# A change to a kernel

A Trainium2 kernel in Tile for eight cores. Each change is traced through the code before it is run; then its result is given, and at the end why.

## The reference

~~~python
import numpy as np
import jax
import jax.numpy as jnp
def _softmax(x, axis=-1):
    return jax.nn.softmax(x, axis=axis)
def _gelu(x):
    return jax.nn.gelu(x, approximate=True)
def _silu(x):
    return jax.nn.silu(x)
def _sigmoid(x):
    return jax.nn.sigmoid(x)
def _layernorm(x, axis=-1, eps=1e-05):
    m = jnp.mean(x, axis=axis, keepdims=True)
    v = jnp.var(x, axis=axis, keepdims=True)
    return (x - m) / jnp.sqrt(v + eps)
def _scatter_add(tgt, idx, src, axis=0):
    return tgt.at[idx].add(src)
def _segment_sum(src, seg, n):
    return jax.ops.segment_sum(src, seg, n)
kernel_name = 'mk_seq_preln_d1_jaxref_r8_780300'
def setup_float32(seed: int=0):
    np.random.seed(seed)
    _w = jnp.asarray
    def _L0_attn_setup():
        import jax, jax.numpy as jnp
        import numpy as np
        NUM_HEADS = 16
        def _l2_normalize_complex(z):
            n = jnp.sqrt(jnp.sum(jnp.abs(z) ** 2, axis=-1, keepdims=True))
            return z / n
        key = jax.random.key(0)
        k1, k2, k3, k4 = jax.random.split(key, 4)
        B, S, D = (4, 512, 256)
        scale = 1.0 / np.sqrt(D)
        return {'x': jax.random.normal(k1, (B, S, D), dtype=jnp.float32), 'W_q': jax.random.normal(k2, (D, D), dtype=jnp.float32) * scale, 'W_kv': jax.random.normal(k3, (D, D), dtype=jnp.float32) * scale, 'W_o': jax.random.normal(k4, (D, D), dtype=jnp.float32) * scale}
    _L0_attn_in = _L0_attn_setup()
    def _L0_ffn_setup():
        import jax, jax.numpy as jnp
        import numpy as np
        B_, S, D = (2, 256, 256)
        F_ = 1024
        R = 16
        H = 16
        HD = D // H
        MOD_SCALE = 0.1
        EPS = 1e-06
        def _rmsnorm(x, w):
            v = jnp.mean(x * x, axis=-1, keepdims=True)
            return x * jax.lax.rsqrt(v + EPS) * w
        def _attention(x, Wq, Wk, Wv, Wo):
            b, s, d = x.shape
            q = (x @ Wq.T).reshape(b, s, H, HD)
            k = (x @ Wk.T).reshape(b, s, H, HD)
            v = (x @ Wv.T).reshape(b, s, H, HD)
            scores = jnp.einsum('bqhd,bkhd->bhqk', q, k) / np.sqrt(HD).astype(np.float32)
            causal = jnp.tril(jnp.ones((s, s), bool))
            scores = jnp.where(causal, scores, jnp.finfo(scores.dtype).min)
            probs = jax.nn.softmax(scores, axis=-1)
            out = jnp.einsum('bhqk,bkhd->bqhd', probs, v).reshape(b, s, d)
            return out @ Wo.T
        key = jax.random.key(0)
        ks = jax.random.split(key, 12)
        sd = 0.02
        return {'hidden_states': jax.random.normal(ks[0], (B_, S, D), jnp.float32), 'ln1_w': jnp.ones((D,), jnp.float32), 'ln2_w': jnp.ones((D,), jnp.float32), 'Wq': jax.random.normal(ks[1], (D, D), jnp.float32) * sd, 'Wk': jax.random.normal(ks[2], (D, D), jnp.float32) * sd, 'Wv': jax.random.normal(ks[3], (D, D), jnp.float32) * sd, 'Wo': jax.random.normal(ks[4], (D, D), jnp.float32) * sd, 'A': jax.random.normal(ks[5], (D, R), jnp.float32) * (0.01 / np.sqrt(D)), 'B': jax.random.normal(ks[6], (R, F_), jnp.float32) * (0.01 / np.sqrt(R)), 'W_in_base': jax.random.normal(ks[7], (F_, D), jnp.float32) * sd, 'W_up_base': jax.random.normal(ks[8], (F_, D), jnp.float32) * sd, 'W_down': jax.random.normal(ks[9], (D, F_), jnp.float32) * sd}
    _L0_ffn_in = _L0_ffn_setup()
    _d = {'L0_attn_x': _L0_attn_in['x'], 'L0_attn_W_q': _L0_attn_in['W_q'], 'L0_attn_W_kv': _L0_attn_in['W_kv'], 'L0_attn_W_o': _L0_attn_in['W_o'], 'L0_ffn_ln1_w': _L0_ffn_in['ln1_w'], 'L0_ffn_ln2_w': _L0_ffn_in['ln2_w'], 'L0_ffn_Wq': _L0_ffn_in['Wq'], 'L0_ffn_Wk': _L0_ffn_in['Wk'], 'L0_ffn_Wv': _L0_ffn_in['Wv'], 'L0_ffn_Wo': _L0_ffn_in['Wo'], 'L0_ffn_A': _L0_ffn_in['A'], 'L0_ffn_B': _L0_ffn_in['B'], 'L0_ffn_W_in_base': _L0_ffn_in['W_in_base'], 'L0_ffn_W_up_base': _L0_ffn_in['W_up_base'], 'L0_ffn_W_down': _L0_ffn_in['W_down']}
    _x0 = _d['L0_attn_x']
    _d['L0_attn_x'] = jax.random.normal(jax.random.fold_in(jax.random.key(0), 1), (1, 1024, 256), dtype=_x0.dtype)
    del _x0
    return _d
def reference_float32(L0_attn_x, L0_attn_W_q, L0_attn_W_kv, L0_attn_W_o, L0_ffn_ln1_w, L0_ffn_ln2_w, L0_ffn_Wq, L0_ffn_Wk, L0_ffn_Wv, L0_ffn_Wo, L0_ffn_A, L0_ffn_B, L0_ffn_W_in_base, L0_ffn_W_up_base, L0_ffn_W_down):
    def _L0_attn_ref(x, W_q, W_kv, W_o):
        import jax, jax.numpy as jnp
        import numpy as np
        NUM_HEADS = 16
        def _l2_normalize_complex(z):
            n = jnp.sqrt(jnp.sum(jnp.abs(z) ** 2, axis=-1, keepdims=True))
            return z / n
        B, S, D = x.shape
        H = NUM_HEADS
        hd = D // H
        q = (x @ W_q.T).reshape(B, S, H, hd)
        kv = (x @ W_kv.T).reshape(B, S, H, hd)
        qf = jnp.fft.fft(q, axis=-1)
        kvf = jnp.fft.fft(kv, axis=-1)
        qf = _l2_normalize_complex(qf)
        kvf = _l2_normalize_complex(kvf)
        kvf = jnp.cumsum(kvf, axis=1)
        qv = qf * kvf
        values_hat = jnp.fft.ifft(qv, axis=-1).real.astype(x.dtype)
        values_hat = values_hat.reshape(B, S, D)
        return values_hat @ W_o.T
    def _L0_ffn_ref(hidden_states, ln1_w, ln2_w, Wq, Wk, Wv, Wo, A, B, W_in_base, W_up_base, W_down):
        import jax, jax.numpy as jnp
        import numpy as np
        B_, S, D = (2, 256, 256)
        F_ = 1024
        R = 16
        H = 16
        HD = D // H
        MOD_SCALE = 0.1
        EPS = 1e-06
        def _rmsnorm(x, w):
            v = jnp.mean(x * x, axis=-1, keepdims=True)
            return x * jax.lax.rsqrt(v + EPS) * w
        def _attention(x, Wq, Wk, Wv, Wo):
            b, s, d = x.shape
            q = (x @ Wq.T).reshape(b, s, H, HD)
            k = (x @ Wk.T).reshape(b, s, H, HD)
            v = (x @ Wv.T).reshape(b, s, H, HD)
            scores = jnp.einsum('bqhd,bkhd->bhqk', q, k) / np.sqrt(HD).astype(np.float32)
            causal = jnp.tril(jnp.ones((s, s), bool))
            scores = jnp.where(causal, scores, jnp.finfo(scores.dtype).min)
            probs = jax.nn.softmax(scores, axis=-1)
            out = jnp.einsum('bhqk,bkhd->bqhd', probs, v).reshape(b, s, d)
            return out @ Wo.T
        residual = hidden_states
        x = _rmsnorm(hidden_states, ln1_w)
        attn = _attention(x, Wq, Wk, Wv, Wo)
        mod = MOD_SCALE * jnp.tanh(attn @ A)
        h = _rmsnorm(residual, ln2_w)
        gate_pre = h @ W_in_base.T + mod * (h @ A) @ B
        gate = jax.nn.silu(gate_pre)
        up = h @ W_up_base.T
        mlp_out = gate * up @ W_down.T
        return residual + mlp_out
    x = L0_attn_x
    x = x + _L0_attn_ref(_layernorm(x, axis=-1), L0_attn_W_q, L0_attn_W_kv, L0_attn_W_o)
    x = x + _L0_ffn_ref(_layernorm(x, axis=-1), L0_ffn_ln1_w, L0_ffn_ln2_w, L0_ffn_Wq, L0_ffn_Wk, L0_ffn_Wv, L0_ffn_Wo, L0_ffn_A, L0_ffn_B, L0_ffn_W_in_base, L0_ffn_W_up_base, L0_ffn_W_down)
    return x
_drawn_inputs = setup_float32
def setup_float32(seed=0):
    import zlib
    import numpy as np
    out = dict(_drawn_inputs(seed))
    spreads = {'L0_ffn_ln1_w': (1.0, 0.6), 'L0_ffn_ln2_w': (1.0, 0.6)}
    factors = {'L0_ffn_Wq': 64.0,
     'L0_ffn_Wk': 64.0,
     'L0_ffn_Wv': 64.0,
     'L0_ffn_Wo': 64.0,
     'L0_ffn_A': 64.0,
     'L0_ffn_B': 64.0,
     'L0_ffn_W_in_base': 3.098,
     'L0_ffn_W_up_base': 3.048,
     'L0_ffn_W_down': 3.063}
    for name, (base, spread) in spreads.items():
        noise = np.random.default_rng([zlib.crc32(name.encode()), seed]).standard_normal(out[name].shape)
        drawn = base * np.exp(spread * noise) if base else spread * noise
        out[name] = jnp.asarray(drawn.astype(out[name].dtype))
    for name, factor in factors.items():
        out[name] = (out[name] * factor).astype(out[name].dtype)
    return out
def setup_inputs():
    return {k: jnp.asarray(v).astype(jnp.bfloat16) for k, v in setup_float32(0).items()}
def reference(**inputs):
    out = reference_float32(**{k: v.astype(jnp.float32) for k, v in inputs.items()})
    return jax.tree.map(lambda v: v.astype(jnp.bfloat16), out)
~~~

## The kernel

This version passes the check below.

~~~python
import numpy as np
import ml_dtypes
from concourse import mybir
import concourse.bass as bass
from concourse.replica_groups import CoreAddress, get_dma_mask_from_physical, logical_to_physical_core_id
AF = mybir.ActivationFunctionType
AL = mybir.AluOpType
AX = mybir.AxisListType
BF = mybir.dt.bfloat16
F32 = mybir.dt.float32
EN = mybir.EngineType
NEG = -1.0e30
ONES2 = 1.0019378662109375
ALL8 = ("core_a", "core_b", "hbm")
PLAN = '''
N00*3 N01 N00 N01*2 N00 N01 N00 N01*2 N11 R00 N11 R01 N11*2 M01 R11 M00 N10 E00a N10*3 S000 S010 S000 S010 S000 S010
S000 S010 R10 S000 S010 S000 S010 S000 S010 N20 X000 N20*3 X010 R20 M10 N21 E10a N21*3 S110 S101 S110 S101 S110 S101
R21 S110 S101 S111 S101*2 S111 N30 S111 X110 S111*3 P00 N30*3 X101 R30 M20 X111 S100 N31 S100*3 N31 E20a N31*2 X100
R31 S210 N40 S210*3 S211 N40 S211 N40*2 S211 X210 S211 S201 S211 S201*4 P01 P10 R40 X211 M30 N41 S200*3 E30a S200
N41*2 X201 N41 S311*2 R41 N50 S311*2 X200 N50*2 S300 N51 S300*3 N51 X311 N51 P21 P20 R50 X300 M40 N60 S310*3 N60
S310 N60 E40a S301 N61 S301*3 X310 N61*2 S400*4 P11 R60 X301 M50 X400 T00 S410 S401 S410 S401*2 S410*2 T01 E50d X401
X410 S411*3 M60 W00d S500 S510 S500 S510 S500 S510 E60a S500 S510 S500 S510 S500 S510 U10 X411 X500 P31 P41 S600
S610 S600 S610 S600 S610 S600 S610 S600 S610 P30 P40 U11 X600 n0 T10 T11 P51 P50 P61 W10a P60 U00 n1 U01 V10d V00a
'''.split()
def input_shard_spec():
    return {"L0_attn_x": (None, ALL8, None)}
def _constants():
    j = np.arange(8)
    d = np.arange(16)
    c = np.cos(2 * np.pi * np.outer(d, j) / 16)
    s = np.sin(2 * np.pi * np.outer(d, j) / 16)
    alt = (-1.0) ** d
    dre, dim = c / 4.0, -s / 4.0
    dim[:, 0] = alt / 4.0
    ga1, ga2, gb = c / 8.0, -c / 8.0, -s / 8.0
    ga1[:, 0] = 1.0 / 16
    ga2[:, 0] = alt / 16
    gb[:, 0] = 0.0
    e8 = np.eye(8)
    dft = np.concatenate([np.kron(e8, dre), np.kron(e8, dim)], 1)
    inv = np.concatenate([np.kron(e8, ga1), np.kron(e8, ga2), np.kron(e8, gb)], 1)
    w = np.array([1.0] + [2.0] * 7)
    ss = np.kron(np.eye(16), np.outer(w, np.ones(8)))
    ident = np.eye(128)
    i = np.arange(128)
    mask = np.where(i[None, :] <= i[:, None], 0.0, NEG)
    def halves(m):
        h = m.reshape(2, 64, 128).transpose(1, 0, 2).reshape(64, 256)
        return np.concatenate([h, h], 0)
    idh, mkh = halves(ident), halves(mask)
    for p in (63, 127):
        idh[p, 128:192], idh[p, 192:256] = 1.0, 0.0
        mkh[p, 192:256] = NEG
    bdm = (i[:, None] // 16 == np.arange(8)[None, :]).astype(float)
    crit = np.concatenate([dft, ident, ss], 1)
    rest = np.concatenate([inv, idh, mkh, bdm], 1)
    cen = np.concatenate([np.eye(256) - 1.0 / 256, np.full((256, 1), 1.0 / 256)], 1)
    sgn = np.concatenate([np.full((256,), -1.0), [1.0]])
    cen = np.concatenate([cen[:128], cen[128:], np.broadcast_to(sgn, (128, 257))], 1)
    before = (np.arange(8)[None, :] < np.arange(8)[:, None]).astype(np.float32)
    before = np.ascontiguousarray(np.broadcast_to(before[:, None, :], (8, 128, 8)))
    return crit.astype(ml_dtypes.bfloat16), rest.astype(ml_dtypes.bfloat16), cen.astype(ml_dtypes.bfloat16), before
def kernel(tc, ins, outs):
    nc = tc.nc
    out = outs[0]
    crit_np, rest_np, cen_np, before_np = _constants()
    crit_d = nc.inline_tensor(crit_np, name="c_crit")
    rest_d = nc.inline_tensor(rest_np, name="c_rest")
    cen_d = nc.inline_tensor(cen_np, name="c_cen")
    before_d = nc.inline_tensor(before_np, name="c_before")
    groups = [list(range(8))]
    mm = nc.tensor.matmul
    with tc.sbuf_pool(name="sb", bufs=1) as sb, tc.psum_pool(name="ps", bufs=1) as ps:
        uid = [0]
        def psum(tag, shape, dt=F32):
            uid[0] += 1
            return ps.tile(shape, dt, name=f"{tag}{uid[0]}", tag=tag, bufs={"nat": 2, "st": 3, "o": 1}[tag])
        def act(o, i, func, **kw):
            nc.scalar.activation(out=o, in_=i, func=func, **kw)
        def evac(eng, o, i):
            if eng == "a":
                act(o, i, AF.Copy)
            else:
                nc.vector.tensor_copy(out=o, in_=i)
        def sbt(name, shape, dt=BF):
            return sb.tile(shape, dt, name=name)
        x_sb = sbt("x_sb", [128, 256])
        crit = sbt("crit", [128, 384])
        rest = sbt("rest", [128, 712])
        cen = sbt("cen", [128, 771])
        wq1 = sbt("wq1", [128, 2, 256])
        wkv1 = sbt("wkv1", [128, 2, 256])
        wo1 = sbt("wo1", [128, 2, 256])
        before = sbt("before", [128, 8], F32)
        lnw = sbt("lnw", [128, 4])
        lnf = sbt("lnf", [128, 4], F32)
        wqk = sbt("wqk", [128, 4, 256])
        wv = sbt("wv", [128, 2, 256])
        woa = sbt("woa", [128, 2, 256])
        amat = sbt("amat", [128, 2, 16])
        bmat = sbt("bmat", [16, 1024])
        win = sbt("win", [128, 8, 256])
        wup = sbt("wup", [128, 8, 256])
        wdn = sbt("wdn", [128, 2, 1024])
        tot_all = sbt("tot_all", [128, 8, 2], F32)
        qk = sbt("qk", [128, 2, 8, 128])
        vall = sbt("vall", [128, 8, 34])
        mod_all = sbt("mod_all", [128, 8, 16])
        out_all = sbt("out_all", [128, 8, 256])
        wz = sbt("wz", [128, 128])
        eps = sbt("eps", [128, 2], F32)
        ones = sbt("ones", [128, 128], F32)
        mxt = [sbt(f"mxt{i}", [128, 3, 128]) for i in range(3)]
        dft, ident, ssw = crit[:, 0:128], crit[:, 128:256], crit[:, 256:384]
        inv = rest[:, 0:192]
        idh = rest[:, 192:448].rearrange("p (a b) -> p a b", a=2)
        mkh = rest[:, 448:704].rearrange("p (a b) -> p a b", a=2)
        bdm = rest[:, 704:712]
        order = tc.manual_schedule(engines={EN.PE, EN.Activation, EN.DVE, EN.Pool, EN.SP})
        coll = tc.collective(
            replica_groups=groups,
            shared_outs=[tot_all[:], qk[:], vall[:], mod_all[:], out_all[:]],
            sems=7,
        )
        with order:
            nc.scalar.preload_act_table_set("natural_log_exp_and_others")
            nc.sync.dma_start(out=x_sb[:], in_=ins["L0_attn_x"][0, :, :])
            nc.sync.dma_start(out=crit[:], in_=crit_d[:, :])
            nc.sync.dma_start(out=wkv1[:], in_=ins["L0_attn_W_kv"][:, :].rearrange("(b p) i -> p b i", p=128))
            nc.sync.dma_start(out=wq1[:], in_=ins["L0_attn_W_q"][:, :].rearrange("(b p) i -> p b i", p=128))
            nc.sync.dma_start(out=wo1[:], in_=ins["L0_attn_W_o"][:, :].rearrange("(b p) i -> p b i", p=128))
            nc.sync.dma_start(out=cen[:], in_=cen_d[:, :])
            nc.sync.dma_start(out=rest[:], in_=rest_d[:, :])
            nc.vector.memset(wz[:].bitcast(F32), 0.0)
            nc.vector.memset(eps[:, 0:1], 1e-5)
            nc.vector.memset(eps[:, 1:2], 1e-11)
            nc.vector.memset(qk[:, 0].rearrange("p a b -> p (a b)").bitcast(F32), 0.0)
            nc.gpsimd.memset(qk[:, 1].rearrange("p a b -> p (a b)").bitcast(F32), ONES2)
            nc.gpsimd.memset(vall[:].rearrange("p a b -> p (a b)").bitcast(F32), ONES2)
            for t in mxt:
                nc.gpsimd.memset(t[:].rearrange("p a b -> p (a b)").bitcast(F32), 0.0)
            nc.vector.memset(ones[:], 1.0)
            for n, key in enumerate(("L0_ffn_Wq", "L0_ffn_Wk")):
                nc.sync.dma_start(out=wqk[:, 2 * n:2 * n + 2, :], in_=ins[key][:, :].rearrange("(b p) i -> p b i", p=128))
            nc.sync.dma_start(out=wv[:], in_=ins["L0_ffn_Wv"][:, :].rearrange("(b p) i -> p b i", p=128))
            nc.sync.dma_start(out=woa[:], in_=ins["L0_ffn_Wo"][:, :].rearrange("(b p) i -> p b i", p=128))
            pid = nc.sync.partition_id()
            nc.sync.dma_start(out=before[:], in_=before_d[bass.ds(pid, 1), :, :].rearrange("a p r -> (a p) r"))
            src = ins["L0_ffn_W_in_base"][:, :].rearrange("(b p) i -> p b i", p=128)
            for h in range(2):
                nc.sync.dma_start(out=win[:, 2 * h:2 * h + 2, :], in_=src[:, 2 * h:2 * h + 2, :])
            nc.gpsimd.dma_start(out=amat[:], in_=ins["L0_ffn_A"][:, :].rearrange("(b p) i -> p b i", p=128))
            with nc.allow_non_contiguous_dma(reason="small strided parameter loads"):
                nc.gpsimd.dma_start(out=lnw[:, 0:2], in_=ins["L0_ffn_ln1_w"][:].rearrange("(b p) -> p b", p=128))
                nc.gpsimd.dma_start(out=lnw[:, 2:4], in_=ins["L0_ffn_ln2_w"][:].rearrange("(b p) -> p b", p=128))
        with coll as cc, tc.manual_schedule(engines={EN.PE, EN.Activation, EN.DVE, EN.Pool, EN.SP}):
            st6 = sbt("st6", [128, 6], F32)
            mv = sbt("mv", [128, 2], F32)
            rs = sbt("rs", [128, 1], F32)
            xl = sbt("xl", [128, 256])
            nc.vector.bn_stats(out=st6[:], in_=x_sb[:])
            nc.vector.bn_aggr(out=mv[:], in_=st6[:])
            act(rs[:], mv[:, 1:2], AF.Ln, bias=eps[:, 0:1])
            act(rs[:], rs[:], AF.Exp, scale=-0.5)
            nc.vector.tensor_scalar(out=xl[:], in0=x_sb[:], scalar1=mv[:, 0:1], scalar2=rs[:], op0=AL.subtract, op1=AL.mult)
            dmean = sbt("dmean", [128, 2, 128])
            nc.gpsimd.tensor_scalar(out=dmean[:, 0], in0=ident, scalar1=mv[:, 0:1], scalar2=None, op0=AL.mult)
            dm32 = sbt("dm32", [128, 128], F32)
            nc.gpsimd.tensor_scalar(out=dm32[:], in0=ident, scalar1=mv[:, 0:1], scalar2=None, op0=AL.mult)
            nc.gpsimd.tensor_tensor(out=dmean[:, 1], in0=dm32[:], in1=dmean[:, 0], op=AL.subtract)
            wf = sbt("wf", [128, 2, 2, 2, 128])
            xt = sbt("xt", [128, 2, 128])
            ob = psum("o", [128, 512])
            def warm(n, dst=None):
                d = psum("st", [128, 128])[:] if dst is None else dst
                for _ in range(n):
                    mm(d, lhsT=wz[:], rhs=wz[:], start=True, stop=True)
            def fold(n, w):
                for ib in range(2):
                    p = psum("st", [128, 2, 128])
                    for o in range(2):
                        mm(p[:, :, 64 * o:64 * o + 64], lhsT=w[:, o, ib * 128:(ib + 1) * 128],
                           rhs=dft.rearrange("p (c f) -> p c f", c=2), start=True, stop=True)
                    evac("ad"[ib], wf[:, n, ib], p[:])
            def spectra(n):
                p = psum("nat", [128, 2, 128])[:]
                for c in range(2):
                    for ib in range(2):
                        mm(p[:, c, :], lhsT=wf[:, n, ib, c, :], rhs=xt[:, ib, :], start=ib == 0, stop=ib == 1)
                sq = sbt(f"sq{n}", [128, 2, 128])
                act(sq[:], p, AF.Square)
                return p, sq
            def norms(n, sq):
                s_p = psum("st", [128, 128])
                for c in range(2):
                    mm(s_p[:], lhsT=ssw, rhs=sq[:, c], start=c == 0, stop=c == 1)
                r = sbt(f"rn{n}", [128, 128], F32)
                act(r[:], s_p[:], AF.Ln)
                act(r[:], r[:], AF.Exp, scale=-0.5)
                return r
            warm(22)
            fold(0, wkv1)
            xt_p = psum("nat", [128, 2, 128], BF)
            for b in range(2):
                nc.tensor.transpose(xt_p[:, b, :], xl[:, b * 128:(b + 1) * 128], ident)
            nc.vector.tensor_copy(out=xt[:], in_=xt_p[:])
            fold(1, wq1)
            spk, sqk = spectra(0)
            spq, sqq = spectra(1)
            wot = sbt("wot", [128, 2, 257])
            def wotr(vb):
                p = psum("st", [128, 257])
                for o in range(2):
                    mm(p[:], lhsT=wo1[:, o, vb * 128:(vb + 1) * 128], rhs=cen[:, 257 * o:257 * o + 257], start=o == 0, stop=o == 1)
                nc.vector.tensor_copy(out=wot[:, vb], in_=p[:])
            wotr(0)
            rk = norms(0, sqk)
            wotr(1)
            wof = sbt("wof", [128, 3, 257])
            def wofold(m):
                p = psum("st", [128, 257])
                for vb in range(2):
                    mm(p[64 * vb:64 * vb + 64, :], lhsT=inv[:, 64 * m:64 * m + 64], rhs=wot[:, vb, :], start=True, stop=True)
                return p
            rq = norms(1, sqq)
            kn = sbt("kn", [128, 2, 128], F32)
            tot = sbt("tot", [128, 2], F32)
            for c in range(2):
                nc.vector.tensor_tensor_reduce(out=kn[:, c, :], in0=spk[:, c, :], in1=rk[:], scale=1.0, scalar=0.0,
                                               op0=AL.mult, op1=AL.add, accum_out=tot[:, c:c + 1])
            cc.remote_dma_broadcast_einops(tot_all[:], tot[:], remote_sem=cc.sems[0], repeat="R p c -> S p R c")
            cc.wait_inc(cc.sems[0], 16, acquire=[tot_all[:]])
            nc.gpsimd.tensor_copy(out=lnf[:], in_=lnw[:])
            nc.gpsimd.dma_start(out=bmat[:], in_=ins["L0_ffn_B"][:, :])
            nc.vector.memset(win[0:1, 4, 0:1], 0.0)
            src = ins["L0_ffn_W_in_base"][:, :].rearrange("(b p) i -> p b i", p=128)
            for h in range(2, 4):
                nc.sync.dma_start(out=win[:, 2 * h:2 * h + 2, :], in_=src[:, 2 * h:2 * h + 2, :])
            src = ins["L0_ffn_W_up_base"][:, :].rearrange("(b p) i -> p b i", p=128)
            for h in range(4):
                nc.sync.dma_start(out=wup[:, 2 * h:2 * h + 2, :], in_=src[:, 2 * h:2 * h + 2, :])
            src = ins["L0_ffn_W_down"][:, :].rearrange("(b p) i -> p b i", p=128)
            for b in range(2):
                for h in range(2):
                    nc.sync.dma_start(out=wdn[:, b, 512 * h:512 * h + 512], in_=src[:, b, 512 * h:512 * h + 512])
            w0 = wofold(0)
            act(wof[:, 0], w0[:], AF.Copy)
            w1 = wofold(1)
            act(wof[:, 1], w1[:], AF.Copy)
            w2 = wofold(2)
            act(wof[:, 2], w2[:], AF.Copy)
            x1_p = ob[:, 0:257]
            for z in range(2):
                mm(x1_p, lhsT=dmean[:, z], rhs=cen[:, 514:771], start=z == 0, stop=False)
            mm(x1_p[:, 0:256], lhsT=ident, rhs=x_sb[:], start=False, stop=False)
            qn = sbt("qn", [128, 2, 128], F32)
            kc = sbt("kc", [128, 2, 128], F32)
            def scan(c):
                nc.vector.tensor_tensor_scan(out=kc[:, c, :], data0=ones[:], data1=kn[:, c, :], initial=0.0, op0=AL.mult, op1=AL.add)
            scan(0)
            nc.vector.tensor_tensor(out=qn[:], in0=spq, in1=rq[:, None, :].to_broadcast([128, 2, 128]), op=AL.mult)
            scan(1)
            m_p = psum("st", [128, 2, 16])
            for vb in range(2):
                for o in range(2):
                    mm(m_p[:, vb, :], lhsT=woa[:, o, vb * 128:(vb + 1) * 128], rhs=amat[:, o, :], start=o == 0, stop=o == 1)
            m_sb = sbt("m_sb", [128, 2, 16])
            act(m_sb[:], m_p[:], AF.Copy)
            bd = sbt("bd", [128, 2, 8, 16])
            for vb in range(2):
                nc.gpsimd.tensor_tensor(out=bd[:, vb], in0=m_sb[:, vb:vb + 1, :].to_broadcast([128, 8, 16]),
                                        in1=bdm[:, :, None].to_broadcast([128, 8, 16]), op=AL.mult)
            wqkt = sbt("wqkt", [128, 2, 2, 2, 128])
            for n in range(2):
                tp = psum("st", [128, 2, 256], BF)
                for ib in range(2):
                    for vb in range(2):
                        nc.tensor.transpose(tp[:, ib, vb * 128:(vb + 1) * 128], wqk[:, 2 * n + vb, ib * 128:(ib + 1) * 128], ident)
                for ib in range(2):
                    evac("a", wqkt[:, n, ib].rearrange("p b (s d) -> p b s d", s=8), tp[:, ib].rearrange("p (s b d) -> p b s d", s=8, b=2))
            wint = sbt("wint", [128, 2, 1024])
            wupt = sbt("wupt", [128, 2, 1024])
            wdnt = sbt("wdnt", [128, 8, 256])
            def wtr(dst, src, ib, hf, eng, tag="st", at=0):
                tp = psum(tag, [128, 4, 128], BF) if isinstance(tag, str) else tag[:, 4 * at:4 * at + 4]
                for f in range(4):
                    nc.tensor.transpose(tp[:, f, :], src[:, 4 * hf + f, ib * 128:(ib + 1) * 128], ident)
                pair = dst[:, ib, 512 * hf:512 * hf + 512].rearrange("p (f c) -> p f c", f=4), tp[:, 0:4]
                if eng:
                    evac(eng, *pair)
                return pair
            w10 = wtr(wint, win, 1, 0, None)
            pm = sbt("pm", [128, 2, 8], F32)
            pref = sbt("pref", [128, 2], F32)
            for c in range(2):
                nc.vector.tensor_tensor_reduce(out=pm[:, c, :], in0=tot_all[:, :, c], in1=before[:], scale=1.0, scalar=0.0,
                                               op0=AL.mult, op1=AL.add, accum_out=pref[:, c:c + 1])
            pr = sbt("pr", [128, 2, 2, 128])
            for c in range(2):
                nc.vector.scalar_tensor_tensor(out=pr[:, c], in0=kc[:, c:c + 1, :].to_broadcast([128, 2, 128]), scalar=pref[:, c:c + 1],
                                               in1=qn[:], op0=AL.add, op1=AL.mult)
            evac("d", *w10)
            terms = [(0, 0, 0), (0, 1, 2), (1, 0, 2), (1, 1, 1)]
            for n, (kcix, qix, m) in enumerate(terms):
                mm(x1_p, lhsT=pr[:, kcix, qix, :], rhs=wof[:, m, :], start=False, stop=n == 3)
            rs2 = sbt("rs2", [128, 3], F32)
            junk = sbt("junk", [128, 256])
            act(junk[:], x1_p[:, 0:256], AF.Square, accum_out=rs2[:, 2:3])
            act(rs2[:, 0:1], rs2[:, 2:3], AF.Ln, scale=(1.0 + 1e-6) / 256, bias=eps[:, 1:2])
            act(rs2[:, 0:1], rs2[:, 0:1], AF.Exp, scale=-0.5)
            wtr(wint, win, 0, 0, "d")
            wvt_p = psum("st", [128, 2, 256])
            for ib in range(2):
                for vb in range(2):
                    mm(wvt_p[:, ib, vb * 128:(vb + 1) * 128], lhsT=wv[:, vb, ib * 128:(ib + 1) * 128],
                       rhs=bd[:, vb].rearrange("p h c -> p (h c)"), start=True, stop=True)
            wvt = sbt("wvt", [128, 2, 256])
            act(wvt[:], wvt_p[:], AF.Copy)
            wtr(wint, win, 0, 1, "a")
            tw = psum("nat", [128, 8, 128], BF)
            wa = [wtr(wint, win, 1, 1, None, tw, 0), wtr(wupt, wup, 0, 0, None, tw, 1)]
            for w in wa:
                evac("a", *w)
            u = sbt("u", [128, 256])
            ut1 = sbt("ut1", [128, 2, 128])
            ut2 = sbt("ut2", [128, 2, 128])
            ut_p = []
            for b in range(2):
                sl = slice(b * 128, (b + 1) * 128)
                nc.vector.tensor_scalar(out=u[:, sl], in0=x1_p[:, sl], scalar1=rs2[:, 0:1], scalar2=None, op0=AL.mult)
                ut_p.append(psum("st", [128, 128], BF))
                nc.tensor.transpose(ut_p[b][:], u[:, sl], ident)
            for b in range(2):
                nc.vector.tensor_scalar(out=ut1[:, b], in0=ut_p[b][:], scalar1=lnf[:, b:b + 1], scalar2=None, op0=AL.mult)
            qk_s = [sbt(f"qk_s{b}", [128, 2, 128]) for b in range(2)]
            qk_p = [psum(t, [128, 2, 128]) for t in ("nat", "st")]
            for ib in range(2):
                for b in range(2):
                    for n in range(2):
                        mm(qk_p[b][:, n, :], lhsT=wqkt[:, n, ib, b, :], rhs=ut1[:, ib, :], start=ib == 0 and n == 0, stop=ib == 1 and n == 1)
            for b in range(2):
                evac("da"[b], qk_s[b][:], qk_p[b][:])
            v_p = psum("nat", [128, 256])
            for ib in range(2):
                mm(v_p[:], lhsT=ut1[:, ib, :], rhs=wvt[:, ib, :], start=ib == 0, stop=ib == 1)
            v_s = sbt("v_s", [128, 256])
            act(v_s[:], v_p[:], AF.Copy)
            for b in range(2):
                nc.vector.tensor_scalar(out=ut2[:, b], in0=ut_p[b][:], scalar1=lnf[:, 2 + b:3 + b], scalar2=None, op0=AL.mult)
            tw = psum("nat", [128, 8, 128], BF)
            wd = [wtr(wupt, wup, 1, hf, None, tw, hf) for hf in range(2)]
            for w in wd:
                evac("d", *w)
            for b in range(2):
                cc.remote_dma_broadcast_einops(qk[64 * b:64 * b + 16], qk_s[b][:], remote_sem=cc.sems[1], rearrange="R (S d) g t -> S d g R t")
            cc.remote_dma_broadcast_einops(vall[:, :, 1:33], v_s[:], remote_sem=cc.sems[2], rearrange="R t (S f) -> S t R f")
            cc.wait_inc(cc.sems[1], 32, acquire=[qk[:]])
            cc.wait_inc(cc.sems[2], 16, acquire=[vall[:]])
            act(rs2[:, 1:2], rs2[:, 2:3], AF.Ln, scale=1.0 / 256, bias=eps[:, 0:1])
            act(rs2[:, 1:2], rs2[:, 1:2], AF.Exp, scale=-0.5)
            r1 = sbt("r1", [128, 2], F32)
            nc.gpsimd.tensor_scalar(out=r1[:, 0:1], in0=rs2[:, 1:2], scalar1=1.0, scalar2=None, op0=AL.add)
            nc.vector.tensor_copy(out=r1[:, 1:2], in_=x1_p[:, 256:257])
            res = sbt("res", [128, 256], F32)
            wtr(wupt, wup, 0, 1, "a")
            act(res[:], x1_p[:, 0:256], AF.Identity, scale=r1[:, 0:1], bias=r1[:, 1:2])
            res2 = sbt("res2", [128, 2, 256])
            nc.gpsimd.tensor_copy(out=res2[:, 0], in_=res[:])
            nc.gpsimd.tensor_tensor(out=res2[:, 1], in0=res[:], in1=res2[:, 0], op=AL.subtract)
            units = ((0, 1), (7,), (6,), (5,), (4,), (3,), (2,))
            blocks = [[(j, qt, kt) for j, qt in enumerate(un) for kt in range(qt + 1)] for un in units]
            o_f = ob[:, 0:272].rearrange("p (q c) -> p q c", q=8)
            pt = [sbt(f"pt{i}", [128, 2, 8, 128]) for i in range(3)]
            qm = [sbt(f"qm{i}", [128, 3, 128]) for i in range(3)]
            pts, qms = {}, {}
            od = ob[:, 384:512]
            SPLIT = ()
            def rows(h):
                return slice(64 * h, 64 * h + 64)
            def diag(p, r, c, natural):
                ops = []
                for z in range(2):
                    k = slice(64 * z, 64 * z + 64)
                    w, x = (idh[r, z, :], mkh[r, z, k]) if natural else (mkh[r, z, :], idh[r, z, k])
                    ops.append(lambda z=z, w=w, x=x: mm(p[:, c + 64 * z:c + 64 * z + 64], lhsT=w, rhs=x, start=False, stop=z == 1))
                return ops
            def fill(i, h, p):
                r = rows(h)
                ops, red, c = [], [], 0
                for j, qt in enumerate(units[i]):
                    nk, base, k = qt + 1, c, 0
                    while k < nk:
                        n = min(nk - k, 4 - (c // 128) % 4)
                        ops.append(lambda c=c, n=n, k=k, qt=qt, nk=nk: mm(
                            p[:, c:c + 128 * n], lhsT=qk[r, 0, qt, :], rhs=qk[r, 1, k:k + n, :], start=True, stop=k + n != nk))
                        c += 128 * n
                        k += n
                    ops += diag(p, r, c - 128, True)
                    red.append((j, base, c))
                return ops, red
            def scores(i, h, bl, p):
                r = rows(h)
                ops = []
                for s, (j, qt, kt) in enumerate(bl):
                    ops.append(lambda s=s, j=j, qt=qt, kt=kt: mm(p[:, 128 * s:128 * s + 128], lhsT=qk[r, 1, kt, :], rhs=qm[i % 3][r, j, :], start=True, stop=kt != qt))
                    if kt == qt:
                        ops += diag(p, r, 128 * s, False)
                return ops
            joint = (0, 5, 6)
            todo, tiles, reds = {}, {}, {}
            def step_N(i, h):
                key = ("N", i, h)
                if key not in todo:
                    if i in joint:
                        if ("n", i) not in tiles:
                            tiles["n", i] = psum("nat", [128, 2, 512])
                        p = tiles["n", i][:, h]
                    else:
                        p = tiles["n", i, h] = psum("nat", [128, 1024])
                    todo[key], reds[i] = fill(i, h, p)
                todo[key].pop(0)()
            def step_R(i, k):
                for j, c0, c1 in reds[i]:
                    if i not in joint:
                        nc.vector.tensor_reduce(out=mxt[i % 3][:, j, 32 + 64 * k:33 + 64 * k], in_=tiles["n", i, k][:, c0:c1], axis=AX.X, op=AL.max, negate=True)
                    elif j == k:
                        nc.vector.tensor_reduce(out=mxt[i % 3][:, j, 32:128:64], in_=tiles["n", i][:, :, c0:c1], axis=AX.X, op=AL.max, negate=True)
            def step_M(i, k):
                un = units[i]
                if i in SPLIT:
                    r = rows(k)
                    for w, x in ((mxt[i % 3][:, 0, r], ident), (ident[:, r], qk[:, 0, un[0], :])):
                        mm(od[r, :], lhsT=w, rhs=x, start=x is ident, stop=x is not ident)
                    return
                if ("m", i) not in tiles:
                    tiles["m", i] = od.rearrange("p (a b) -> p a b", a=1) if len(un) == 1 else psum("st", [128, 4, 128])
                p, j = tiles["m", i], len(un) - 1 - k
                mm(p[:, j], lhsT=mxt[i % 3][:, j, :], rhs=ident, start=True, stop=False)
                mm(p[:, j], lhsT=ident, rhs=qk[:, 0, un[j], :], start=False, stop=True)
            def step_E(i, k, eng):
                if i in SPLIT:
                    evac(eng, qm[i % 3][rows(k), 0, :], od[rows(k), :])
                else:
                    n = len(units[i])
                    evac(eng, qm[i % 3][:, 0:n], tiles["m", i][:, 0:n])
            def step_S(i, h, half):
                key = ("S", i, h, half)
                if key not in todo:
                    if i in joint and i:
                        if ("s", i) not in tiles:
                            tiles["s", i] = psum("nat", [128, 2, 4, 128])
                        todo[key] = scores(i, h, blocks[i], tiles["s", i][:, h].rearrange("p s q -> p (s q)"))
                    else:
                        p = tiles[i, h, half] = psum("st", [128, 512])
                        todo[key] = scores(i, h, blocks[i][4 * half:4 * half + 4], p)
                todo[key].pop(0)()
            def step_X(i, h, half):
                if i in joint and i:
                    n = len(blocks[i])
                    act(pt[i % 3][:, :, 0:n, :], tiles["s", i][:, :, 0:n], AF.Exp, scale=0.25)
                else:
                    n = len(blocks[i][4 * half:4 * half + 4])
                    act(pt[i % 3][:, h, 4 * half:4 * half + n, :], tiles[i, h, half][:].rearrange("p (s q) -> p s q", s=4)[:, 0:n], AF.Exp, scale=0.25)
            def step_P(i, h):
                if units[i][0] in (2, 3) and "last" not in tiles:
                    tiles["last"] = psum("st", [128, 2, 34])
                for s, (j, qt, kt) in enumerate(blocks[i]):
                    o = tiles["last"][:, qt - 2] if qt in (2, 3) else o_f[:, qt - 2 * (qt > 3)]
                    mm(o[:, 17 * h:17 * h + 17], lhsT=pt[i % 3][:, h, s, :], rhs=vall[:, kt, 17 * h:17 * h + 17], start=kt == 0, stop=kt == qt)
            ups = sbt("ups", [128, 8, 128])
            def proj(d, w, hf, stop, fbs=range(4)):
                for fb in fbs:
                    for ib in range(2):
                        c = 512 * hf + 128 * fb
                        mm(d[:, fb, :], lhsT=w[:, ib, c:c + 128], rhs=ut2[:, ib, :],
                           start=fb == 0 and ib == 0, stop=stop and fb == 3 and ib == 1)
            def step_U(hf, k):
                if k == 0:
                    tiles["u", hf] = psum("st", [128, 4, 128])
                proj(tiles["u", hf], wupt, hf, True, range(2 * k, 2 * k + 2))
            def step_V(hf, _, eng):
                evac(eng, ups[:, 4 * hf:4 * hf + 4], tiles["u", hf][:])
            def step_T(q, k):
                if k == 0:
                    tiles["t", q] = psum("nat", [128, 4, 256], BF)
                for f in range(2 * k, 2 * k + 2):
                    for o in range(2):
                        fb = 4 * q + f
                        nc.tensor.transpose(tiles["t", q][:, f, o * 128:(o + 1) * 128], wdn[:, o, fb * 128:(fb + 1) * 128], ident)
            def step_W(q, _, eng):
                evac(eng, wdnt[:, 4 * q:4 * q + 4, :], tiles["t", q][:])
            gate = []
            def GATE(hf):
                gate.append(psum("st", [128, 4, 128]))
                proj(gate[hf], wint, hf, False)
            rl = sbt("rl", [128, 8, 2], F32)
            on = sbt("on", [128, 8, 2, 16], F32)
            md = sbt("md", [128, 8, 16])
            def norm(o, q0, q1, parts):
                nc.vector.reciprocal(out=rl[:, q0:q1], in_=o[:, :, 0:34:33])
                nc.vector.tensor_tensor(out=on[:, q0:q1], in0=o[:, :, 1:33].rearrange("p q (h c) -> p q h c", h=2),
                                        in1=rl[:, q0:q1, :, None].to_broadcast([128, q1 - q0, 2, 16]), op=AL.mult)
                for d, p0, p1 in parts:
                    nc.vector.tensor_tensor(out=md[:, d:d + p1 - p0], in0=on[:, p0:p1, 0], in1=on[:, p0:p1, 1], op=AL.add)
            def step_n(k):
                if k == 0:
                    norm(o_f[:, 0:6], 0, 6, ((0, 0, 2), (4, 2, 6)))
                else:
                    norm(tiles["last"], 6, 8, ((2, 6, 8),))
            steps = dict(N=step_N, R=step_R, M=step_M, E=step_E, S=step_S, X=step_X, P=step_P, U=step_U, V=step_V, T=step_T, W=step_W, n=step_n)
            for word in PLAN:
                word, _, times = word.partition("*")
                for _ in range(int(times or 1)):
                    steps[word[0]](*(int(c) if c.isdigit() else c for c in word[1:]))
            nc.scalar.preload_act_table_set("silu_and_others")
            cc.remote_dma_broadcast_einops(mod_all[:], md[:], remote_sem=cc.sems[3], rearrange="R p S c -> S p R c")
            cc.wait_inc(cc.sems[3], 16, acquire=[mod_all[:]])
            GATE(0)
            GATE(1)
            ha_p = psum("nat", [16, 128])
            for ib in range(2):
                mm(ha_p[:], lhsT=amat[:, ib, :], rhs=ut2[:, ib, :], start=ib == 0, stop=ib == 1)
            hat = sbt("hat", [16, 128], F32)
            nc.vector.tensor_scalar(out=hat[:], in0=ha_p[:], scalar1=0.1, scalar2=None, op0=AL.mult)
            mod_p = psum("nat", [16, 2, 512])
            for r in range(8):
                for z in range(2):
                    k = slice(64 * z, 64 * z + 64)
                    mm(mod_p[:, z, 0:64], lhsT=mod_all[k, r, :], rhs=ident[k, k], start=r == 0, stop=r == 7)
            th = sbt("th", [16, 2, 64], F32)
            act(th[:], mod_p[:, :, 0:64], AF.Tanh)
            warm(6, od)
            m2 = sbt("m2", [16, 128])
            nc.vector.tensor_tensor(out=m2[:], in0=th[:].rearrange("p a b -> p (a b)"), in1=hat[:], op=AL.mult)
            gs = sbt("gs", [128, 8, 128])
            gu = sbt("gu", [128, 8, 128])
            y_p = ob[:, 0:256]
            for fb in range(8):
                mm(gate[fb // 4][:, fb % 4, :], lhsT=bmat[:, fb * 128:(fb + 1) * 128], rhs=m2[:], start=False, stop=fb % 4 == 3)
            warm(4, od)
            for z in range(2):
                mm(y_p, lhsT=ident, rhs=res2[:, z], start=z == 0, stop=False)
            for k in range(4):
                sl = slice(2 * k, 2 * k + 2)
                act(gs[:, sl], gate[k // 2][:, 2 * (k % 2):2 * (k % 2) + 2], AF.Silu)
                nc.vector.tensor_tensor(out=gu[:, sl], in0=gs[:, sl], in1=ups[:, sl], op=AL.mult)
                for fb in range(2 * k, 2 * k + 2):
                    mm(y_p, lhsT=gu[:, fb, :], rhs=wdnt[:, fb, :], start=False, stop=fb == 7)
            y = sbt("y", [128, 256])
            act(y[:], y_p, AF.Copy)
            parts = ((1, 3), (3, 6), (6, 8))
            for arm in tc.SwitchCoreId([EN.Pool, EN.SP]):
                rank = arm.logical % 8
                me = logical_to_physical_core_id(arm.logical, arm.node_id_4)
                root = logical_to_physical_core_id(arm.logical - rank, arm.node_id_4)
                dst = CoreAddress.from_physical(root)
                mask = get_dma_mask_from_physical(me, root)
                if rank == 0:
                    rows8 = out[0, :, :].rearrange("(r p) f -> p r f", r=8, p=128)
                    nc.sync.dma_start(out=rows8[:, 0, :], in_=y[:])
                    for n, (r0, r1) in enumerate(parts):
                        total = 0
                        for r in range(r0, r1):
                            src = logical_to_physical_core_id(arm.logical + r, arm.node_id_4)
                            total += bin(get_dma_mask_from_physical(src, root)).count("1")
                        cc.wait_inc(cc.sems[4 + n], total, acquire=[out_all[:, r0:r1, :]])
                        nc.sync.dma_start(out=rows8[:, r0:r1, :], in_=out_all[:, r0:r1, :])
                else:
                    part = next(n for n, (r0, r1) in enumerate(parts) if r0 <= rank < r1)
                    cc.remote_dma(out_all[:, rank, :], y[:], remote_sem=cc.sems[4 + part], pid=dst.pnc, routing_id=dst.rid, dma_engine_mask=mask)
~~~

## The check

Each version is built for the chip and then run in the instruction-level simulator with its race detector on. The run must end, and the outputs must be finite and agree with the reference within bounds. A version can fail by a data race, a semaphore race, a deadlock, NaN or inf, wrong values, a read of memory that it has not written, or a refusal by the build. The simulator fills memory that was never written with NaN and refuses most reads of bytes that still belong to an earlier tile. Tile gives a tile its slot at its first write; tiles of one tag take their slots in the order in which the code first writes them, while other ready work may be reordered; a deadlock over slots is found when the kernel is built.

## Change 1, to the kernel above

~~~diff
--- before.py
+++ after.py
@@ -13,14 +13,14 @@
 ONES2 = 1.0019378662109375
 ALL8 = ("core_a", "core_b", "hbm")
 PLAN = '''
-N00*3 N01 N00 N01*2 N00 N01 N00 N01*2 N11 R00 N11 R01 N11*2 M01 R11 M00 N10 E00a N10*3 S000 S010 S000 S010 S000 S010
-S000 S010 R10 S000 S010 S000 S010 S000 S010 N20 X000 N20*3 X010 R20 M10 N21 E10a N21*3 S110 S101 S110 S101 S110 S101
-R21 S110 S101 S111 S101*2 S111 N30 S111 X110 S111*3 P00 N30*3 X101 R30 M20 X111 S100 N31 S100*3 N31 E20a N31*2 X100
-R31 S210 N40 S210*3 S211 N40 S211 N40*2 S211 X210 S211 S201 S211 S201*4 P01 P10 R40 X211 M30 N41 S200*3 E30a S200
-N41*2 X201 N41 S311*2 R41 N50 S311*2 X200 N50*2 S300 N51 S300*3 N51 X311 N51 P21 P20 R50 X300 M40 N60 S310*3 N60
-S310 N60 E40a S301 N61 S301*3 X310 N61*2 S400*4 P11 R60 X301 M50 X400 T00 S410 S401 S410 S401*2 S410*2 T01 E50d X401
-X410 S411*3 M60 W00d S500 S510 S500 S510 S500 S510 E60a S500 S510 S500 S510 S500 S510 U10 X411 X500 P31 P41 S600
-S610 S600 S610 S600 S610 S600 S610 S600 S610 P30 P40 U11 X600 n0 T10 T11 P51 P50 P61 W10a P60 U00 n1 U01 V10d V00a
+N00*4 N01*3 N00 N01 N00 N01*2 N11 R00 N11 R01 N11*2 R11 N10*4 M01 M00 R10 N20 E00a N20 S010*3 N20 S010 N20 S010*3
+M11 R20 X010 S000*2 N21 S000*5 E11a N21*3 X000 M10 R21 S111*3 E10a S111*3 N31 S101*2 X111 S101 N31 S101*3 N31*2 P00
+P01 R31 X101 M20 N30 S110*4 E20a N30*3 X110 S201 S211 S201 S211 S201 S211 R30 S201 S211 S201 S211 N40 X201 N40*2
+S210 N40 S210*3 X211 P11 R40 M30 X210 S100 N41 S100*3 E30a S200 N41 S200 N41*2 S200 X100 S200 N50 S310 R41 S310*3
+N50*2 N51 X200 S301 N51*2 S301*3 P10 R50 X310 M40 N60 S311*4 E40a N60*2 X301 N61 S300*3 N61 S300 N61 X311 P21 R60
+X300 P20 M50 S411 S400 S411 S400 S411 S400 E50a S400 S410*2 X411 S410*2 P30 X400 M60 S401 S510 S401 S510 S401 X410
+S510 E60d S510 S500 S510*2 S500*5 S600 S610 X401 S600 S610 S600 S610 X500 S600 S610 S600 S610 P31 P41 P40 H00 U10 n0
+G00a U11 X600 T10 P51 T11 V10a P50 P61 P60 T00 W10a n1 T01 U00 W00d U01 V00d
 '''.split()
 def input_shard_spec():
     return {"L0_attn_x": (None, ALL8, None)}
@@ -374,7 +374,7 @@
             qm = [sbt(f"qm{i}", [128, 3, 128]) for i in range(3)]
             pts, qms = {}, {}
             od = ob[:, 384:512]
-            SPLIT = ()
+            SPLIT = (1,)
             def rows(h):
                 return slice(64 * h, 64 * h + 64)
             def diag(p, r, c, natural):
@@ -502,12 +502,22 @@
                                         in1=rl[:, q0:q1, :, None].to_broadcast([128, q1 - q0, 2, 16]), op=AL.mult)
                 for d, p0, p1 in parts:
                     nc.vector.tensor_tensor(out=md[:, d:d + p1 - p0], in0=on[:, p0:p1, 0], in1=on[:, p0:p1, 1], op=AL.add)
+            hat = sbt("hat", [16, 128], F32)
+            def step_H(_, k):
+                tiles["h"] = psum("st", [16, 128])
+                for ib in range(2):
+                    mm(tiles["h"][:], lhsT=amat[:, ib, :], rhs=ut2[:, ib, :], start=ib == 0, stop=ib == 1)
+            def step_G(_, k, eng):
+                if eng == "a":
+                    act(hat[:], tiles["h"][:], AF.Copy, scale=0.1)
+                else:
+                    nc.vector.tensor_scalar(out=hat[:], in0=tiles["h"][:], scalar1=0.1, scalar2=None, op0=AL.mult)
             def step_n(k):
                 if k == 0:
                     norm(o_f[:, 0:6], 0, 6, ((0, 0, 2), (4, 2, 6)))
                 else:
                     norm(tiles["last"], 6, 8, ((2, 6, 8),))
-            steps = dict(N=step_N, R=step_R, M=step_M, E=step_E, S=step_S, X=step_X, P=step_P, U=step_U, V=step_V, T=step_T, W=step_W, n=step_n)
+            steps = dict(N=step_N, R=step_R, M=step_M, E=step_E, S=step_S, X=step_X, P=step_P, U=step_U, V=step_V, T=step_T, W=step_W, H=step_H, G=step_G, n=step_n)
             for word in PLAN:
                 word, _, times = word.partition("*")
                 for _ in range(int(times or 1)):
@@ -517,11 +527,6 @@
             cc.wait_inc(cc.sems[3], 16, acquire=[mod_all[:]])
             GATE(0)
             GATE(1)
-            ha_p = psum("nat", [16, 128])
-            for ib in range(2):
-                mm(ha_p[:], lhsT=amat[:, ib, :], rhs=ut2[:, ib, :], start=ib == 0, stop=ib == 1)
-            hat = sbt("hat", [16, 128], F32)
-            nc.vector.tensor_scalar(out=hat[:], in0=ha_p[:], scalar1=0.1, scalar2=None, op0=AL.mult)
             mod_p = psum("nat", [16, 2, 512])
             for r in range(8):
                 for z in range(2):
~~~

### Trace

1. Hunks in order.
   - `PLAN` is replaced whole. It issues N, R, M, E, S, X, P, U, V, T, W and n in a new order and adds the words `H00` and `G00a`. It touches tags "nat" (2 slots of two banks), "st" (3 slots of one bank), and the one "o" bank that holds `o_f` and `od`.
   - `SPLIT = (1,)` sends unit 1 through the half branches of `step_M` and `step_E`, on `od` rows 0:64 and 64:128.
   - `step_H` and `step_G` are added, with `hat` moved up. The tile "h" takes tag "st", where `ha_p` took "nat".
   - The dictionary gains H and G.
   - The old `ha_p` and `hat` block is removed.

2. Do the plan's counts exhaust each list without popping an empty one? `fill` gives 6 ops for unit 0 (1+2+1+2), 4 for units 1 to 4 (two chunks and two diag), and 3 for units 5 and 6. In the plan N00 is 4+1+1=6 and N01 is 3+1+2=6. N11 is 1+1+2, N10 is 4, N20 is 1+1+1+1, N21 is 1+3, and N31 is 1+1+2. N30 is 1+3, N40 is 1+2+1, N41 is 1+1+2, N50 is 1+2, N51 is 1+2, N60 is 1+2, and N61 is 1+1+1. All agree.

3. For `scores`, unit 0 has three blocks and two diagonals, so 7. S010 is 3+1+3 and S000 is 2+5. Unit 1 half 1 has 4+2=6: S111 is 3+3 and S101 is 2+1+3. Its half 0 has 4: S110*4 and S100 1+3. Unit 2 half 1 has 5, and S201 and S211 each count 5; S210 is 1+3 and S200 is 1+1+1+1. Unit 3 has 4 in each half: S310 1+3, S301 1+3, S311 4, S300 3+1. Unit 4 half 1 has 3: S411 3 and S401 3; half 0 has S400 4 and S410 2+2. Unit 5 has 6: S510 2+1+1+2 and S500 1+5. Unit 6 has 5: S600 and S610 count 5 each. No list is short or overrun.

4. Does each R, M, E, S, X, P follow its producer? R00 and R01 come after the last N01, and they reduce both heads. R11 follows N11*2 and R10 follows N10*4. M01 and M00 need R00 and R01, which precede them. M20 comes after R20 and R21, M30 after R31 and R30, M40 after R40 and R41, M50 after R50, M60 after R60. S20* and S21* follow E20a; S310 follows E30a; S411 follows E40a; S510 follows E50a; the first S600 follows E60d. P00 and P01 follow X000 and X010; P11 follows X111 and X110; P10 follows X101 and X100. P21, P20, P30, P31, P41 and P40 each follow both their halves, X401 included. P51 and P50 follow X500, P61 and P60 follow X600. `n0` reads `o_f[:, 0:6]`, which P0 to P4 fill, and P40 is the last of those before it. `n1` follows P60. Every read has an earlier writer.

5. Are the reused SBUF rings overwritten too early in program order? `pt[0]` for unit 3 starts at X310, after P01. For unit 6 it is X600, after P31 and P30. `pt[1]` for unit 4 starts at X411, after P10. `pt[2]` for unit 5 is X500, after P20 and P21. `qm[1]` is rewritten at E40a, after S100*3. `qm[2]` at E50a comes after S200, and `qm[0]` at E60d after the last S300. For `mxt[0]`, R31 follows M00; for `mxt[1]`, R40 follows M10. The orders hold.

6. Could "nat" deadlock? First writes run n0, n11, n10, n20, n21, n31, n30, n40, n41, n50, n60, s5, s6, t1, t0, `mod_p`. Each needs the tile two before it released. n10 needs R01, n20 needs R11, n21 needs R10, n31 needs R20, n30 needs R21, n40 needs R31, n41 needs R30. n50 needs R40, issued before `N50`; n41 is then still live, so exactly two are live. n60 needs R41, s5 needs R50, s6 needs R60, t1 needs X500, t0 needs X600 and `mod_p` needs W10a. Each release is written earlier in the plan.

7. The same for "st", three back: m0, s010, s000, s111, s101, s110, s201, s211, s210, s100, s200, s310, s301, s311, s300, s411, s400, s410, s401, h, u1, last, u0, gate0, gate1. s111 needs E00a, s101 needs X010, s110 needs X000, s201 needs X111, s211 needs X101, s210 needs X110. s100 needs X201, s200 X211, s310 X210, s301 X100, s311 X200, s300 X310, s411 X301. The tight one is s410, with s411 and s400 still live; it needs s300, released by X300 at the start of that line. s401 needs X411, h needs X400, u1 X410, last X401, u0 G00a, gate0 V10a, and gate1 n1. Every one precedes, so no cycle is found.

8. SPLIT: does the half path write right values? For k=1, `mxt[1][:, 0, 64:128]` as lhsT with `ident` gives `od[64+m, n] = mxt[n, 64+m]`, so column 96, which R11 wrote as `33 + 64*k - 1`, lands on row 96; the other columns are the zeros of the memset. The second matmul, `ident[:, r]` against `qk[:, 0, 7, :]`, adds the query rows with `start=False`. `E11a` copies `od[64:128]` to `qm[1][64:128, 0]`; S111 and S110 read only those rows. M10 and E10a do rows 0:64 before S101. Values match the unsplit path.

9. Can a `start` in `od` wipe another group's bits in the "o" bank? The Trainium skill's PSUM page says the clear covers the whole bank over the written quadrants. Each M pair sits in one step, and each (qt, h) group in `step_P` runs from `kt == 0` to `kt == qt` without interruption, on the in-order PE. No group is open when another starts. M and P all have K=128, so different row tiles do not meet in that bank. ScalarE's read of `od[64:128]` against PE's later writes is a same-tile, same-bank dependency that Tile serialises.

10. Row tiles elsewhere: h=0 and h=1 matmuls interleave, as in S201/S211 or S600/S610. Non-joint ones use different tiles; joint ones use `[:, h]` of 512 fp32, a bank each. Within unit 0's bank the first group's diagonals end before the next start. Different row tiles never share a live bank.

11. H and G: `H00` passes (0, 0) and `G00a` passes (0, 0, "a"), matching the signatures. `amat` and `ut2` are written long before. ScalarE reads PSUM and writes `hat` fp32 in SBUF, legal; `AF.Copy` with `scale=0.1` gives 0.1 times the input by func(scale·in). `hat` is made once and read by `m2` later. The removed block carried no waits.

12. The tail: U10, U11, then V10a; U00, U01, then V00d; T10, T11, then W10a; T00, T01, then W00d. `ups` and `wdnt` are complete before the gate loop.

13. Weighing: no fault was found. The riskiest new access is the half-row `od` use beside P groups in one bank; it is closed by both matmuls of `step_M` being in one step and by the complete groups of `step_P`. Residual doubt lies in the builder's handling of scaled Copy. The forecast is a pass.

Verdict before the run: it passes the check (chance of passing: 90 in 100).

### Result

The version passed the check.

## Why change 1 passed

A near version produced NaN or inf:

~~~text
concourse.bass_interp.WorkerFailure: Worker process crashed during simulation: 1 (exit code 1), 2 (exit code 1), 3 (exit code 1), 4 (exit code 1), 5 (exit code 1), 6 (exit code 1), 8 (exit code 1)
Worker 1 raised bass_rust.NonfiniteError: dt.float32@st43_553_set:[[512, 128], [1, 512]]_acted has 15 nonfinite elements, 0.02288818359375%
(The other workers' errors are in this exception's `raised`, and on stderr.)
~~~

From that version to this one (the hunks that bear on the fault; 3 others are left out):

~~~diff
--- before.py
+++ after.py
@@ -14,13 +14,12 @@
 ALL8 = ("core_a", "core_b", "hbm")
 PLAN = '''
-N00*4 N01*3 N00 N01 N00 N01*2 N11 R00 N11 R01 N11*2 R11 N10*4 M01 M00 R10 M11 E00a N20 E11a S010 N20 S010*4 N20*2
-S010*2 S111 S000 S111 S000*2 S111 S000 R20 X010 S111 S000 S111 S000 S111 S000 N21 X000 N21*3 P01 X111 M10 R21 P00
-M20 N30 S110*3 E10a S110 E20a N30*3 X110 S101*3 R30 S101*2 N31 S101 S100*3 X101 S100 N31*3 M21 S200 R31 S200*2 E21a
-S200 X100 N40 S210*2 N40 S210 N40 S210 N40 P11 X200 R40 M30 N41 S201*2 X210 S201*3 N41*2 E30d N41 S211 X201 S211*2
-N50 R41 S211*2 S311 N50 S311 N50 X211 S311*2 N51 S301*4 N51*2 X311 P20 R50 X301 M40 S310 N60 S310*2 E40a S310 N60*2
-S300 N61 S300*2 X310 S300 N61*2 S400*4 P10 R60 X300 P31 P21 X400 M50 P30 S401 S410 S401 S410 S401 S410 E50a S410
-S411 X401 S411*2 S500 S510 S500 S510 X410 S500 S510 S500 S510 S500 S510 S500 S510 M60 X411 U10 X500 E60d U11 S600
-S610 S600 S610 S600 S610 V10d S600 S610 S600 S610 P40 X600 P41 P51 T10 n0 P50 T11 P60 P61 U00 W10a n1 U01 T00 T01
-V00d W00d
+N00*4 N01*3 N00 N01 N00 N01*2 N11 R00 N11 R01 N11*2 R11 N10*4 M01 M00 R10 N20 E00a N20 S010*3 N20 S010 N20 S010*3
+M11 R20 X010 S000*2 N21 S000*5 E11a N21*3 X000 M10 R21 S111*3 E10a S111*3 N31 S101*2 X111 S101 N31 S101*3 N31*2 P00
+P01 R31 X101 M20 N30 S110*4 E20a N30*3 X110 S201 S211 S201 S211 S201 S211 R30 S201 S211 S201 S211 N40 X201 N40*2
+S210 N40 S210*3 X211 P11 R40 M30 X210 S100 N41 S100*3 E30a S200 N41 S200 N41*2 S200 X100 S200 N50 S310 R41 S310*3
+N50*2 N51 X200 S301 N51*2 S301*3 P10 R50 X310 M40 N60 S311*4 E40a N60*2 X301 N61 S300*3 N61 S300 N61 X311 P21 R60
+X300 P20 M50 S411 S400 S411 S400 S411 S400 E50a S400 S410*2 X411 S410*2 P30 X400 M60 S401 S510 S401 S510 S401 X410
+S510 E60d S510 S500 S510*2 S500*5 S600 S610 X401 S600 S610 S600 S610 X500 S600 S610 S600 S610 P31 P41 P40 H00 U10 n0
+G00a U11 X600 T10 P51 T11 V10a P50 P61 P60 T00 W10a n1 T01 U00 W00d U01 V00d
 '''.split()
 def input_shard_spec():
@@ -376,5 +375,5 @@
             pts, qms = {}, {}
             od = ob[:, 384:512]
-            SPLIT = (1, 2)
+            SPLIT = (1,)
             def rows(h):
                 return slice(64 * h, 64 * h + 64)
~~~

Units 1 to 6 all put their queries, joined with the negated row maxima, into the same bytes, `od = ob[:, 384:512]`, a fixed slice that no pool rotates. Each E must therefore be issued before the next M on the same rows. This version keeps that order: `M10 R21 S111*3 E10a`, and only later `M20 ... E20a`, `M30 ... E30a`, on to `M60 ... E60d`. `M10` writes rows 0:64 only, and `E11a` has by then been issued for `M11`'s rows 64:128.

The near version had `SPLIT = (1, 2)` and `M10 R21 P00 M20 N30 S110*3 E10a`. There `M20` overwrote rows 0:64 before `E10a` copied them, so `qm[1]` held query tile 6 with its own maximum for head 0. Tile orders those accesses as written, so no race arises; the data is simply wrong.

Counting `psum()` calls from the first one in the kernel through that plan makes `st43` the tile of `S101`: unit 1, head 0, key tiles 4 to 7. The subtracted maximum covered each query's keys only up to its own place in tile 6. `S101` leaves key tile 6 unmasked and adds key tile 7, so scores outside that maximum could overflow the `Exp` of `X101`. The message's 15 elements are 15 of 128 x 512. The rule comes from the code, and the message's tile name confirms it.

The trace in hindsight. The forecast was right. The recounts of steps 2, 3, 6 and 7 agree with `PLAN`, and step 8's column 96 is right.

The deciding order was never traced, however. Step 5 checks `pt`, `qm` and `mxt` for early overwriting but leaves out `od`. Step 9 asks about accumulate bits and engine collisions in that bank, not about `M20` replacing data that `E10a` has yet to read. Step 13's two reasons (paired matmuls, complete P groups) held in the near version too, which failed.

The pass settles the doubt about `AF.Copy` with `scale=0.1` for the build and the simulator; a chip run is not run.

To carry over. When a reordered plan shares one fixed PSUM slice between successive units, check for each row range that every copy out is issued before the next unit's write; the tile dependencies keep the written order and cannot restore the intended one.
